# A change to a kernel

A Trainium2 kernel in raw Bass. Each change is traced through the code before it is run; then its result is given, and at the end why.

## The inputs

From the reference program:

~~~python
kernel_name = 'mk_xattn_ffn_d4_seqx_r8_f45ad8'
~~~

The reference program's inputs, by name, type and shape:

~~~text
x: float32 [4, 256, 128]
ctx_1024: float32 [4, 256, 128]
_lenS2: int32 [4]
mask_BxS2_bf1: bool [4, 256]
mask_1x1xSxS2_if1: int32 [1, 1, 256, 256]
L0_xattn_W_q: float32 [128, 128]
L0_xattn_W_k: float32 [128, 128]
L0_xattn_W_v: float32 [128, 128]
L0_xattn_W_o: float32 [128, 128]
L0_ffn_shared_w1: float32 [512, 128]
L0_ffn_shared_b1: float32 [512]
L0_ffn_shared_w2: float32 [128, 512]
L0_ffn_shared_b2: float32 [128]
L0_ffn_router_w: float32 [8, 128]
L0_ffn_router_b: float32 [8]
L0_ffn_spec_w1: float32 [8, 512, 128]
L0_ffn_spec_b1: float32 [8, 512]
L0_ffn_spec_w2: float32 [8, 128, 512]
L0_ffn_spec_b2: float32 [8, 128]
L1_xattn_wq: float32 [128, 128, 8]
L1_xattn_wk: float32 [128, 128, 8]
L1_xattn_wv: float32 [128, 128, 8]
L1_xattn_bu: float32 [128, 8]
L1_xattn_bv: float32 [128, 8]
L1_xattn_wo: float32 [128, 8, 128]
L1_xattn_pos_w: float32 [128, 128]
L1_ffn_g1: float32 [128]
L1_ffn_be1: float32 [128]
L1_ffn_mix_w: float32 [128, 128]
L1_ffn_mix_b: float32 [128]
L1_ffn_g2: float32 [128]
L1_ffn_be2: float32 [128]
L1_ffn_router_w: float32 [128, 8]
L1_ffn_w1: float32 [8, 128, 512]
L1_ffn_b1: float32 [8, 512]
L1_ffn_w2: float32 [8, 512, 128]
L1_ffn_b2: float32 [8, 128]
L2_xattn_w_q: float32 [128, 128]
L2_xattn_w_k: float32 [128, 128]
L2_xattn_w_v: float32 [128, 128]
L2_xattn_w_o: float32 [128, 128]
L2_ffn_Wr: float32 [128, 8]
L2_ffn_W1: float32 [8, 128, 512]
L2_ffn_W2: float32 [8, 512, 128]
L3_xattn_Wq: float32 [128, 128]
L3_xattn_bq: float32 [128]
L3_xattn_Wk: float32 [128, 128]
L3_xattn_bk: float32 [128]
L3_xattn_Wv: float32 [128, 128]
L3_xattn_bv: float32 [128]
L3_xattn_Wo: float32 [128, 128]
L3_xattn_bo: float32 [128]
L3_ffn_wr: float32 [128, 8]
L3_ffn_br: float32 [8]
L3_ffn_w1: float32 [8, 128, 512]
L3_ffn_b1: float32 [8, 512]
L3_ffn_w2: float32 [8, 512, 128]
L3_ffn_b2: float32 [8, 128]
~~~

## The kernel

This version passes the check below. Parts that the changes do not touch are left out, as marked.

~~~python
import concourse.bass as bass
from concourse import mybir
from contextlib import ExitStack
B, S, D = 4, 256, 128
TOK = B * S
NT = TOK // 128
F, E = 512, 8
FC = F // 128
H1 = 8
BH1 = B * H1
POS = 128
WIN = 2 * S - 1
LN_EPS = 1e-5
BIG_NEG = -float(2 ** 30)
L0_NEG = -float(2 ** 32)
L1_NEG = -3.0e38
NARROW = {"a0": (8, 16, 0.25), "a2": (16, 8, float(8 ** -0.5)), "a3": (16, 8, 1.0)}
LAYER_OF = {"a0": 0, "a2": 1, "a3": 2}
PAIRS = ((0, 0), (0, 1), (1, 0), (1, 1), (0, 2), (2, 0))
MASK_ROW = 96
ROWS = {"a0": 128, "a2": 96, "a3": 96}
FFN = {"f0": (9, 2), "f1": (8, 2), "f2": (8, 2), "f3": (8, 1)}
def build(nc, A, out):
    fp32, bf16, i32, u8 = mybir.dt.float32, mybir.dt.bfloat16, mybir.dt.int32, mybir.dt.uint8
    fp32r = mybir.dt.float32r
    ALU, ACT, AX = mybir.AluOpType, mybir.ActivationFunctionType, mybir.AxisListType
    ctx = ExitStack()
    with ctx:
        def sb(name, shape, dt=fp32):
            return ctx.enter_context(nc.sbuf_tensor(name, shape, dt))
        made = {}
        def sem(name):
            if name not in made:
                made[name] = ctx.enter_context(nc.semaphore(name.replace(".", "_")))
            return made[name]
        narrow = {k: B * h for k, (h, _, _) in NARROW.items()}
        COUNTS = {n: [("a0", c("a0")), ("a2", c("a2")), ("a3", c("a3"))] for n, c in {
# ... lines 38 to 53 left out
        def at(key, name, v):
            base = 0
            for k, total in COUNTS[name]:
                if k == key:
                    assert 0 < v <= total, (key, name, v)
                    return sem(name), base + v
                base += total
            raise KeyError(key)
        def on_act(i):
            return i % 4 == 2
        def probs_in_sbuf(key, i):
            return at(key, "pta", (i + 2) // 4) if on_act(i) else at(key, "pte", i + 1 - (i + 2) // 4)
        arena = -(-nc.sbuf_base // 32) * 32
        sb("arena", [128, 4096])
        def place(name, at_byte, shape, dt=fp32):
            return nc.alloc_sbuf_tensor_at(name, shape, dt, offset=arena + at_byte)
        x = sb("x_res", [128, NT, D])
        xn = place("xn", 0, [128, NT, D])
        xm = sb("xm", [128, NT, D])
        nT = [place("nT0", 4096, [128, TOK]), sb("nT1", [128, TOK])]
        cx = sb("cx", [128, NT, D])
        cT = sb("cT", [128, TOK])
        W = sb("W", [128, 9, 2 * F])
# ... lines 77 to 79 left out
        P = [place(f"P{i}", 8192 + 2048 * i, [128, 2, S]) for i in range(2)]
        PTs = [place(f"PTs{i}", 12288 + 2048 * i, [128, 2, S]) for i in range(2)]
# ... lines 82 to 89 left out
        QT = sb("QT", [128, TOK])
        KT = sb("KT", [128, TOK])
# ... lines 92 to 129 left out
        ST = big[:, 10240:18432].rearrange("p (c n q) -> p c n q", c=2, n=BH1)
        Va = late[:, 0:4096].rearrange("p (t h w) -> p t h w", t=NT, w=32)
        hid = [late[:, 4096 + 2048 * i:6144 + 2048 * i].rearrange("p (c t) -> p c t", c=FC) for i in range(2)]
        PTs.append(late[:, 4096:4608].rearrange("p (c q) -> p c q", c=2))
        wide = late[:, :].rearrange("p (w h m) -> p w h m", w=8, h=H1)
        WQT, WKT, WVT, WO = (wide[:, i] for i in range(4))
        AQK, CVO = WQT, WVT
        WQ = xm
        QF = late[:, 7168:8192].rearrange("p (s t) -> p s t", s=2)
        PWf = QT
        PW = [KT[:, 256 * i:256 * (i + 1)].bitcast(bf16) for i in range(3)]
        QR = [Os[i][:, :] for i in range(2)]
        GT = [att[i][:, 0, :] for i in range(2)]
        nL, nH = (place(n, 4096 * i, [128, TOK], fp32r) for i, n in enumerate(("nL", "nH")))
        wH, wL = ([place(f"{n}{i}", o + 2048 * i, [128, F], fp32r) for i in range(2)] for n, o in (("wH", 8192), ("wL", 12288)))
        scratch = nc.dram_tensor("parts_scratch", [2, 128, 3, TOK], bf16, kind="Internal").ap()
        bank = [ctx.enter_context(nc.psum_tensor(f"bank{i}", [128, 512], fp32)) for i in range(8)]
        M = [6, 7]
        PVB = [4, 5, M[1]]
        block = ctx.enter_context(nc.Block())
        SMALL = 16 * 16
        nexp = lambda key: FFN[key][0]
        ORDER = ["a0", "f0", "a1", "f1", "a2", "f2", "a3", "f3"]
        NEXT = {"f1": "a2", "f2": "a3"}
        KV_STEP = {"f1": 8, "f2": 5}
        def bias_step(key, hf):
            return 5 if (key, hf) == ("f1", 0) else 3
        AFTER = dict(zip(ORDER, ORDER[1:]))
        SLOTLOAD = {"f0": 1, "f1": 2, "f2": 3, "f3": 4}
        def x_ready(eng, key, hf=1):
            n = len(ORDER) if key == "out" else ORDER.index(key)
            if n == 0:
                eng.wait_ge(sem("ld.x"), 16)
# ... lines 163 to 166 left out
            else:
                eng.wait_ge(*at(ORDER[n - 1], "x", 2 * (hf + 1)))
        loads = {"ld.ctx": 16, "ld.x": 16, "ld.aw": 16, "ld.small": 16 * 18}
        @block.sync
        def _(sp):
            sp.dma_start(cx[:, :, :], A["ctx"].rearrange("(t p) d -> p t d", p=128)).then_inc(sem("ld.ctx"), 16)
            sp.dma_start(x[:, :, :], A["x"].rearrange("(t p) d -> p t d", p=128)).then_inc(sem("ld.x"), 16)
            sp.dma_start(aw[:, :, :], A["aw"].rearrange("w i o -> i w o")).then_inc(sem("ld.aw"), 16)
            def expert(key, e):
                prev = {"f1": "f0", "f2": "f1", "f3": "f2"}.get(key)
                if prev and e < FFN[prev][0]:
                    sp.wait_ge(*at(prev, "down", FFN[prev][0] + e + 1))
                sp.dma_start(W[:, e, 0:F], A[f"{key}.w1"][e]).then_inc(sem(f"w.slot{e}"), 16)
                sp.dma_start(W[:, e, F:2 * F].rearrange("p (c d) -> p c d", c=FC),
                             A[f"{key}.w2"][e].rearrange("(c p) d -> p c d", p=128)).then_inc(sem(f"w.slot{e}"), 16)
# ... lines 182 to 194 left out
            for dst, src in small:
                sp.dma_start(dst, src).then_inc(sem("ld.small"), 16)
            loads["ld.small"] = 16 * len(small)
            def stack(key, side, half=None):
# ... lines 199 to 242 left out
        def _(pool):
            chain = [0]
            def link(ins):
                chain[0] += 1
                ins.then_inc(sem("pool.chain"), 1)
                pool.wait_ge(sem("pool.chain"), chain[0])
# ... lines 249 to 266 left out
            def layer_norm_rstd(name):
                ts = slice(4 * int(name[-1]), 4 * int(name[-1]) + 4)
                pool.wait_ge(*at(name, "mv", 1))
                link(pool.tensor_scalar(rstd[:, ts], mv[:, ts, 1], LN_EPS, None, ALU.add))
                pool.tensor_tensor(rstd[:, ts], rstd[:, ts], half[:, ts], ALU.pow).then_inc(sem("rstd"), 1)
                pool.wait_ge(*at(name, "rstd", 1))
            for name in norms:
# ... lines 274 to 280 left out
        def _(dve):
            chain = [0]
            v = nc.vector
            def link(ins):
                chain[0] += 1
                ins.then_inc(sem("dve.chain"), 1)
                dve.wait_ge(sem("dve.chain"), chain[0])
            def norm_stats(key, hf, src):
                n = norms.index(f"{key}.{hf}")
                if n:
                    dve.wait_ge(*at(norms[n - 1], "xn", 4))
                for t in range(4 * hf, 4 * hf + 4):
                    ins = v.bn_stats(stats[:, t, :], src[:, t, :])
                link(ins)
                for t in range(4 * hf, 4 * hf + 4):
                    ins = v.bn_aggr(mv[:, t, :], stats[:, t, :])
                ins.then_inc(sem("mv"), 1)
            def norm_apply(key, hf, src, dst):
                dve.wait_ge(*at(f"{key}.{hf}", "rstd", 1))
                for t in range(4 * hf, 4 * hf + 4):
                    v.tensor_scalar(dst[:, t, :], src[:, t, :], mv[:, t, 0:1], rstd[:, t:t + 1],
                                    ALU.subtract, ALU.mult).then_inc(sem("xn"), 1)
            def query_parts(key, hf):
                dve.wait_ge(sem("st.w"), 16 * (3 * LAYER_OF[key] + 1))
                dve.wait_ge(*at(key, "qt", hf + 1))
                split(QT, slice(512 * hf, 512 * (hf + 1)), "qp")
            def row(i, n=NT):
                return rows[:, i:i + 1, :].broadcast_to([128, n, D])
# ... lines 309 to 326 left out
            ins.then_inc(sem("c.masks"), 1)
            def split(src, cols, done):
                f, (p0, p1, p2) = src[:, cols], (parts[:, c, cols] for c in range(3))
                link(v.tensor_copy(p0, f))
                link(v.tensor_tensor(f, f, p0, ALU.subtract))
                link(v.tensor_copy(p1, f))
                v.tensor_tensor(p2, f, p1, ALU.subtract).then_inc(sem(done), 1)
            def keys_parts(key):
                n = LAYER_OF[key]
                dve.wait_ge(*at(key, "kt", 2))
                if n:
                    dve.wait_ge(sem("st.w"), 16 * 3 * n)
                split(KT, slice(0, TOK), "kp")
# ... lines 340 to 354 left out
            def attention(key):
                H, d, _ = NARROW[key]
                G = H // 4
# ... lines 358 to 368 left out
                def evacuate(i):
                    dve.wait_ge(*at(key, "T", i + 1))
                    if i >= 3:
                        dve.wait_ge(*at(key, "pv", i - 2))
                    v.tensor_copy(PTs[i % 3][:, :, :], bank[2 + i % 2][:, :].rearrange("p (c q) -> p c q", c=2))\
                        .then_inc(sem("pte"), 1)
# ... lines 375 to 390 left out
                def residual(b):
                    dve.wait_ge(*at(key, "out", b + 1))
                    xs = x[:, 2 * b:2 * b + 2, :]
                    ins = v.tensor_tensor(xs, xs, bank[M[0]][:, 0:256].rearrange("p (t d) -> p t d", t=2), ALU.add)
                    if key == "a3":
                        link(ins)
                        ins = v.tensor_tensor(xs, xs, row(6, 2), ALU.add)
                    ins.then_inc(sem("x"), 1)
# ... lines 399 to 421 left out
            def split_input(key, hf):
                cols = slice(512 * hf, 512 * (hf + 1))
                dve.wait_ge(*at(f"{'f1n' if key == 'f1' else key}.{hf}", "nT", 1))
                link(v.tensor_copy(nH[:, cols], nT[1][:, cols]))
                v.tensor_tensor(nL[:, cols], nT[1][:, cols], nH[:, cols].bitcast(fp32), ALU.subtract).then_inc(sem("np"), 1)
            def split_weights(key, u):
                e = u % FFN[key][0]
# ... lines 429 to 432 left out
                else:
                    before = ORDER[ORDER.index(key) - 1]
                    dve.wait_ge(*at(before, "pv", narrow[before]))
                dve.wait_ge(sem(f"w.slot{e}"), 32 * SLOTLOAD[key] if e < 8 else 32)
                link(v.tensor_copy(wH[u % 2][:, :], W[:, e, 0:F]))
                v.tensor_tensor(wL[u % 2][:, :], W[:, e, 0:F], wH[u % 2][:, :].bitcast(fp32), ALU.subtract).then_inc(sem("wp"), 1)
            def router(key, hf):
                nE, keep = FFN[key]
                ts = slice(4 * hf, 4 * hf + 4)
                n = [4, E]
                lgh, exh, selh, combh = lg[:, ts, :], ex[:, ts, :], sel[:, ts, :], comb[:, ts, 0:E]
                tmaxh, tsumh = tmax[:, ts], tsum[:, ts]
                ca, cb = cmp_a[:, ts], cmp_b[:, ts]
                dve.wait_ge(*at(key, "lg", hf + 1))
                src = bank[M[0]][:, 0:4 * E].rearrange("p (t e) -> p t e", e=E)
                if key in ("f0", "f3"):
                    r = int(key == "f3")
                    v.tensor_tensor(lgh, src, rb[:, r:r + 1, :].broadcast_to([128, 4, E]), ALU.add).then_inc(sem("lgc"), 1)
                else:
                    v.tensor_copy(lgh, src).then_inc(sem("lgc"), 1)
                dve.wait_ge(*at(key, "lgc", hf + 1))
                if keep == 2:
                    link(v.tensor_reduce(tmaxh, lgh, AX.X, ALU.max))
                    v.tensor_tensor(exh, lgh, tmaxh.unsqueeze(2).broadcast_to([128, 4, E]), ALU.subtract).then_inc(sem("d"), 1)
                other = lgh.unsqueeze(2).broadcast_to([128, 4, E, E])
                own = lgh.unsqueeze(3).broadcast_to([128, 4, E, E])
                v.tensor_tensor(ca, other, own, ALU.is_gt)
                link(v.tensor_tensor(cb, other, own, ALU.is_equal))
                link(v.tensor_tensor(cb, cb, lowert[:, :, :].unsqueeze(1).broadcast_to([128, 4, E, E]), ALU.mult))
                link(v.tensor_tensor(ca, ca, cb, ALU.add))
                link(v.tensor_reduce(selh, ca, AX.X, ALU.add))
                if keep == 1:
                    v.tensor_scalar(combh, selh, float(keep), None, ALU.is_lt).then_inc(sem("comb"), 1)
                    return
                link(v.tensor_scalar(selh, selh, float(keep), None, ALU.is_lt))
                dve.wait_ge(*at(key, "ex", hf + 1))
                if key == "f1":
                    link(v.tensor_reduce(tsumh, exh, AX.X, ALU.add))
                link(v.tensor_tensor(selh, selh, exh, ALU.mult))
                if key != "f1":
                    link(v.tensor_reduce(tsumh, selh, AX.X, ALU.add))
                link(v.reciprocal(tsumh, tsumh))
                v.tensor_tensor(combh, selh, tsumh.unsqueeze(2).broadcast_to([128, 4, E]), ALU.mult).then_inc(sem("comb"), 1)
            def position_windows():
                dve.wait_ge(sem("ld.pos"), 16)
                pw = PWf[:, 0:WIN]
                res = big[:, 10240:10240 + WIN]
                link(v.tensor_copy(PW[0][:, 0:WIN], pw))
                link(v.tensor_tensor(res, pw, PW[0][:, 0:WIN], ALU.subtract))
                link(v.tensor_copy(PW[1][:, 0:WIN], res))
                v.tensor_tensor(PW[2][:, 0:WIN], res, PW[1][:, 0:WIN], ALU.subtract).then_inc(sem("a1.pw"), 1)
            def ffn(key):
                nE, keep = FFN[key]
                nxt = AFTER.get(key)
                split_weights(key, 0)
                split_weights(key, 1)
                if key != "f1":
                    x_ready(dve, key, 1)
                    norm_stats(key, 1, x)
                    norm_apply(key, 1, x, xn)
                for u in range(2 * nE):
                    hf, e = divmod(u, nE)
                    if u + 2 < 2 * nE:
                        split_weights(key, u + 2)
                    if key == "f1" and u in (0, 1, 2, 4, 5):
                        inner_layer(1, (0, 1, 2, 4, 5).index(u))
                    if u == (6 if key == "f1" else 3):
                        split_input(key, 1)
                    if u == (7 if key == "f1" else 2):
                        router(key, 1)
                    dve.wait_ge(*at(key, "comb", hf + 1))
                    dve.wait_ge(*at(key, "down", u + 1))
                    if u:
                        dve.wait_ge(*at(key, "acc", u))
                    if e == bias_step(key, hf) + 2 and key != "f2":
                        dve.wait_ge(*at(key, "b2a", hf + 1))
                    for i in range(4):
                        t = 4 * hf + i
                        ins = v.scalar_tensor_tensor(x[:, t, :], bank[4 + u % 2][:, 128 * i:128 * (i + 1)], comb[:, t, e:e + 1],
                                                     x[:, t, :], ALU.mult, ALU.add)
                    ins.then_inc(sem("acc"), 1)
                    if e == bias_step(key, hf) + 1 and key != "f2":
                        dve.wait_ge(*at(key, "acc", u + 1))
                        dve.wait_ge(*at(key, "b2", hf + 1))
                        xs = x[:, 4 * hf:4 * hf + 4, :]
                        v.tensor_tensor(xs, xs, bank[M[1]][:, :].rearrange("p (t d) -> p t d", t=4), ALU.add)\
                            .then_inc(sem("b2a"), 1)
                    if key == "f0" and u == 2 * nE - 3:
                        position_windows()
                    if u == KV_STEP.get(key, 99) + 1:
                        keys_parts(NEXT[key])
                    if u == KV_STEP.get(key, 99) + 2:
                        values(NEXT[key])
                    if u == nE and nxt:
                        x_ready(dve, nxt, 0)
                        norm_stats(nxt, 0, x)
                    if u == nE + 1 and nxt:
                        norm_apply(nxt, 0, x, xn)
                    if u == nE + 4 and nxt in NARROW:
                        query_parts(nxt, 0)
            def wide_attention():
                x_ready(dve, "a1", 1)
                norm_stats("a1", 1, x)
                norm_apply("a1", 1, x, xn)
                for qh in range(2):
                    for h in range(H1):
                        k = qh * H1 + h
                        dve.wait_ge(sem("a1.qf"), k + 1)
                        parts = [q.rearrange("p q (b h) -> p b q h", h=H1)[:, :, :, h] for q in Q1]
                        qs = QF[:, k % 2, :].rearrange("p (b q) -> p b q", b=B)
                        rs = P[k % 2][:, :, :].rearrange("p c (b q) -> p (c b) q", q=128)
                        link(v.tensor_tensor(rs, qs, parts[0], ALU.subtract))
                        link(v.tensor_copy(parts[1], rs))
                        v.tensor_tensor(parts[2], rs, parts[1], ALU.subtract).then_inc(sem("a1.q"), 1)
                    for u in range(16):
                        n = qh * 16 + u
                        qb, c = divmod(u, 2)
                        dve.wait_ge(sem("a1.S"), n + 1)
                        if u == 0 and qh:
                            dve.wait_ge(sem("a1.T0"), 32)
                        v.tensor_tensor(ST[:, c, :, 16 * qb:16 * qb + 16].rearrange("p n q -> p q n"),
                                        bank[n % 4][:, :].rearrange("p (q n) -> p q n", n=BH1),
                                        m1bh[:, c:c + 1, :].broadcast_to([128, 16, BH1]), ALU.add).then_inc(sem("a1.st"), 1)
                    def head_max(i):
                        dve.wait_ge(sem("a1.T0"), i + 1)
                        v.tensor_reduce(r1[:, i % 4:i % 4 + 1], bank[i % 2][:, 0:256], AX.X, ALU.max, negate=True)\
                            .then_inc(sem("a1.nm"), 1)
                    def head_scale(i):
                        dve.wait_ge(sem("a1.e"), i + 1)
                        link(v.reciprocal(r2[:, i % 4:i % 4 + 1], r2[:, i % 4:i % 4 + 1]))
                        p = P[i % 2][:, 0, :]
                        v.tensor_scalar(p, p, r2[:, i % 4:i % 4 + 1], None, ALU.mult).then_inc(sem("a1.p"), 1)
                    def head_out(i):
                        dve.wait_ge(sem("a1.G"), i + 1)
                        if i >= 2:
                            dve.wait_ge(sem("a1.o"), i - 1)
                        v.tensor_copy(GT[i % 2], bank[4 + i % 2][:, 0:128]).then_inc(sem("a1.g"), 1)
                    i0 = qh * 32
                    for i in range(32 + 5):
                        if i < 32:
                            head_max(i0 + i)
                        if 1 <= i <= 32:
                            head_scale(i0 + i - 1)
                        if 3 <= i <= 34:
                            head_out(i0 + i - 3)
                        if i >= 11 + 1 and (i - 12) % 8 == 0 and (i - 12) // 8 < B:
                            b = (i - 12) // 8
                            dve.wait_ge(sem("a1.o"), i0 + 8 * b + 8)
                            t = 2 * b + qh
                            v.tensor_tensor(x[:, t, :], x[:, t, :], bank[6 + b % 2][:, 0:128], ALU.add).then_inc(sem("x"), 1)
            def inner_layer(hf, stage):
                ts = slice(4 * hf, 4 * hf + 4)
                if stage == 0:
                    x_ready(dve, "f1", hf)
                    norm_stats("f1", hf, x)
                elif stage == 1:
                    norm_apply("f1", hf, x, xn)
                    dve.wait_ge(*at(f"f1.{hf}", "xn", 4))
                    norm_stats("f1b", hf, xn)
                elif stage == 2:
                    norm_apply("f1b", hf, xn, xm)
                    dve.wait_ge(*at(f"f1b.{hf}", "xn", 4))
                    link(v.tensor_tensor(xm[:, ts, :], xm[:, ts, :], row(0, 4), ALU.mult))
                    v.tensor_tensor(xm[:, ts, :], xm[:, ts, :], row(1, 4), ALU.add).then_inc(sem("f1.n"), 1)
                    dve.wait_ge(sem("f1.n"), hf + 1)
                    link(v.tensor_tensor(xn[:, ts, :], xn[:, ts, :], xm[:, ts, :], ALU.add))
                    link(v.tensor_tensor(xn[:, ts, :], xn[:, ts, :], row(2, 4), ALU.add))
                elif stage == 3:
                    dve.wait_ge(sem("f1.mix"), hf + 1)
                    v.tensor_tensor(xm[:, ts, :], xn[:, ts, :], bank[M[1]][:, :].rearrange("p (t d) -> p t d", t=4), ALU.add)\
                        .then_inc(sem("f1.m"), 1)
                    dve.wait_ge(sem("f1.m"), hf + 1)
                    norm_stats("f1c", hf, xm)
                    link(v.tensor_tensor(x[:, ts, :], x[:, ts, :], xm[:, ts, :], ALU.add))
                elif stage == 4:
                    norm_apply("f1c", hf, xm, xn)
                    dve.wait_ge(*at(f"f1c.{hf}", "xn", 4))
                    link(v.tensor_tensor(xn[:, ts, :], xn[:, ts, :], row(3, 4), ALU.mult))
                    v.tensor_tensor(xn[:, ts, :], xn[:, ts, :], row(4, 4), ALU.add).then_inc(sem("f1.n2"), 1)
            for key in ORDER:
                if key in NARROW:
                    attention(key)
                elif key == "a1":
                    wide_attention()
                else:
                    if key == "f1":
                        for stage in range(5):
                            inner_layer(0, stage)
                        split_input(key, 0)
                        router(key, 0)
                    ffn(key)
        @block.scalar
        def _(act):
            a = nc.scalar
            def copy_T(key, hf, dst):
                act.wait_ge(*at(f"{key}.{hf}", "tr", 1))
                a.activation(dst[:, 512 * hf:512 * (hf + 1)], bank[M[hf if key == "ctx" else 0]][:, :], ACT.Copy).then_inc(sem("nT"), 1)
            def queries(key, hf):
                scale = NARROW[key][2]
                act.wait_ge(*at(key, "q", hf + 1))
                qt = QT[:, 512 * hf:512 * (hf + 1)]
                if key == "a3":
                    ins = a.activation(qt, bank[M[1 - hf]][:, :], ACT.Identity, bias=qkb[:, 0:1])
                else:
                    ins = a.activation(qt, bank[M[1 - hf]][:, :], ACT.Copy, scale=scale)
                ins.then_inc(sem("qt"), 1)
            def router(key, hf):
                if FFN[key][1] == 2:
                    act.wait_ge(*at(key, "d", hf + 1))
                    exh = ex[:, 4 * hf:4 * hf + 4, :]
                    a.activation(exh, exh, ACT.Exp).then_inc(sem("ex"), 1)
            copy_T("ctx", 0, cT)
            copy_T("ctx", 1, cT)
            act.wait_ge(sem("ld.small"), SMALL)
            def project(key):
# ... lines 648 to 655 left out
            def attention(key):
                H, d, scale = NARROW[key]
                n = B * H
                if key == "a0":
                    project(key)
                    copy_T(key, 0, nT[0])
                    queries(key, 0)
                ffn_key = AFTER[key]
                for i in range(n + 17):
                    if i < n:
                        act.wait_ge(*at(key, "nm", i + 1))
                        if i >= 2:
                            act.wait_ge(*at(key, "T", i - 1))
                        for t in range(2):
                            ins = a.activation(P[i % 2][:, t, :], bank[i % 2][:, 256 * t:256 * (t + 1)], ACT.Exp,
                                               bias=negmax[:, i % 4, t:t + 1])
                        ins.then_inc(sem("e"), 1)
                    if 2 <= i <= n + 1 and on_act(i - 2):
                        act.wait_ge(*at(key, "T", i - 1))
                        if i >= 5:
                            act.wait_ge(*at(key, "pv", i - 4))
                        a.activation(PTs[(i - 2) % 3][:, :, :], bank[2 + i % 2][:, :].rearrange("p (c q) -> p c q", c=2), ACT.Copy)\
                            .then_inc(sem("pta"), 1)
                    if i >= 8 and (i - 8) % 4 == 0 and (i - 8) // 4 < n // 4:
                        g = (i - 8) // 4
                        act.wait_ge(*at(key, "pv", 4 * g + 4))
                        if g >= 2:
                            act.wait_ge(*at(key, "ot", g - 1))
                        a.activation(Os[g % 2][:, :], bank[PVB[g % 3]][:, 0:256], ACT.Copy).then_inc(sem("oe"), 1)
                    if i >= H + 10 and (i - H - 10) % H == 0 and (i - H - 10) // H < B:
                        b = (i - H - 10) // H
                        act.wait_ge(*at(key, "attT", b + 1))
                        if b >= 2:
                            act.wait_ge(*at(key, "out", b - 1))
                        a.activation(attT[b % 2][:, :], bank[6][:, 0:256], ACT.Copy).then_inc(sem("ate"), 1)
                    if i == 5:
                        copy_T(key, 1, nT[0])
                    if i == 7:
                        queries(key, 1)
                    if i == 2 * H + 17:
                        copy_T(ffn_key, 0, nT[1])
                    if i == 2 * H + 18:
                        router(ffn_key, 0)
            def wide_weights(i):
                act.wait_ge(sem("a1.pre"), i + 1)
                if i < 4:
                    dst = (AQK, CVO)[i // 2][:, 4 * (i % 2):4 * (i % 2) + 4, :]
                    ins = a.activation(dst, bank[M[i % 2]][:, :].rearrange("p (h m) -> p h m", h=4), ACT.Copy)
                else:
                    ins = a.activation(bst[:, 0, :], bank[M[0]][:, 0:H1], ACT.Copy, scale=float(D) ** -0.5)
                ins.then_inc(sem("a1.w"), 1)
            def ffn(key, nTk):
                nE, keep = FFN[key]
                bi = {"f0": 0, "f1": 1, "f3": 2}.get(key)
                func = {"f0": ACT.Gelu_apprx_tanh, "f1": ACT.Silu, "f2": ACT.Relu, "f3": ACT.Gelu}[key]
                nxt = AFTER.get(key)
                for u in range(2 * nE):
                    hf, e = divmod(u, nE)
                    for c in range(FC):
                        act.wait_ge(*at(key, "up", FC * u + c + 1))
                        if c == 0 and u >= 2:
                            act.wait_ge(*at(key, "down", u - 1))
                        dst = hid[u % 2][:, c, :]
                        if bi is None:
                            ins = a.activation(dst, bank[c][:, :], func)
                        else:
                            ins = a.activation(dst, bank[c][:, :], func, bias=b1[:, bi, FC * e + c:FC * e + c + 1])
                        ins.then_inc(sem("h"), 1)
                    if key == "f1":
                        if u == 3:
                            copy_T("f1", 1, nT[0])
                        if u == 6:
                            copy_T("f1n", 1, nT[1])
                    elif u == 2:
                        copy_T(key, 1, nT[1])
                    if u == (7 if key == "f1" else 3):
                        router(key, 1)
                    if e == bias_step(key, hf) + 1 and key != "f2":
                        act.wait_ge(*at(key, "cT", hf + 1))
                        a.activation(combT[0:nE, 512 * hf:512 * (hf + 1)], bank[M[1]][0:nE, :], ACT.Copy)\
                            .then_inc(sem("cTe"), 1)
                    if key == "f0" and 6 <= u < 11:
                        wide_weights(u - 6)
                    if u == KV_STEP.get(key, 99) + 1:
                        project(NEXT[key])
                    if u == nE + 3 and nxt:
                        copy_T(nxt, 0, nT[0])
                    if u == nE + 4 and nxt in NARROW:
                        queries(nxt, 0)
            def wide_attention():
                scale = float(D) ** -0.5
                act.wait_ge(sem("a1.w"), 5)
                copy_T("a1", 1, nT[0])
                for qh in range(2):
                    for m in range(2 * H1):
                        h = m % H1
                        act.wait_ge(sem("a1.t"), 2 * H1 * qh + m + 1)
                        src = bank[4 + m % 4][:, :].rearrange("p (b q) -> p b q", b=B)
                        if m < H1:
                            k = qh * H1 + h
                            if k >= 2:
                                act.wait_ge(sem("a1.q"), k - 1)
                            if m == 0 and qh:
                                act.wait_ge(sem("a1.S"), 16)
                            a.activation(QF[:, k % 2, :], bank[4 + m % 4][:, :], ACT.Identity,
                                         bias=bst[:, 1, h:h + 1], scale=scale)
                            a.activation(Q1[0].rearrange("p q (b h) -> p b q h", h=H1)[:, :, :, h], src, ACT.Identity,
                                         bias=bst[:, 1, h:h + 1], scale=scale).then_inc(sem("a1.qf"), 1)
                        else:
                            a.activation(T1.rearrange("p q (b h) -> p b q h", h=H1)[:, :, :, h], src, ACT.Identity,
                                         bias=bst[:, 0, h:h + 1], scale=scale).then_inc(sem("a1.te"), 1)
                    i0 = qh * 32
                    for j in range(33):
                        i = i0 + j
                        if j < 32:
                            act.wait_ge(sem("a1.nm"), i + 1)
                            if i >= 2:
                                act.wait_ge(sem("a1.T1"), i - 1)
                            elif i == 0:
                                act.wait_ge(sem("a1.q"), 8)
                            a.activation(P[i % 2][:, 0, :], bank[i % 2][:, 0:256], ACT.Exp, bias=r1[:, i % 4:i % 4 + 1],
                                         accum_out=r2[:, i % 4:i % 4 + 1]).then_inc(sem("a1.e"), 1)
                        if j >= 1:
                            k = i - 1
                            act.wait_ge(sem("a1.T1"), k + 1)
                            if k >= 2:
                                act.wait_ge(sem("a1.G"), k - 1)
                            a.activation(PTs[k % 2][:, 0, :], bank[2 + k % 2][:, 0:256], ACT.Copy).then_inc(sem("a1.pte"), 1)
            for key in ORDER:
                if key in NARROW:
                    attention(key)
                elif key == "a1":
                    wide_attention()
                else:
                    if key == "f1":
                        copy_T("f1", 0, nT[0])
                        copy_T("f1n", 0, nT[1])
                        router(key, 0)
                    ffn(key, nT[1])
        @block.tensor
        def _(pe):
            mm, tr = nc.tensor.matmul, nc.tensor.transpose
            reader = {}
            def take(k):
                if k in reader:
                    pe.wait_ge(*reader.pop(k))
                return bank[k]
            def turn(key, hf, src, ready):
                k = M[hf if key == "ctx" else 0]
                dst = take(k)
                for i in range(4):
                    t = 4 * hf + i
                    pe.wait_ge(*ready(t))
                    ins = tr(dst[:, 128 * i:128 * (i + 1)], src[:, t, :], ident[:, :])
                ins.then_inc(sem("tr"), 1)
                reader[k] = at(f"{key}.{hf}", "nT", 1)
            def turn_norm(key, hf):
                turn(key, hf, xn, lambda t: at(f"{key}.{hf}", "xn", t - 4 * hf + 1))
            def queries(key, hf):
                pe.wait_ge(*at(f"{key}.{hf}", "nT", 1))
                dst = take(M[1 - hf])
                mm(dst[:, :], aw[:, 4 * LAYER_OF[key], :], nT[0][:, 512 * hf:512 * (hf + 1)], start=True, stop=True).then_inc(sem("q"), 1)
                reader[M[1 - hf]] = at(key, "qt", hf + 1)
            def logits(key, hf):
                nTk = nT[1]
                pe.wait_ge(sem("ld.small"), SMALL)
                pe.wait_ge(*at(f"{'f1n' if key == 'f1' else key}.{hf}", "nT", 1))
                dst = take(M[0])
                for i in range(4):
                    t = 4 * hf + i
                    ins = mm(dst[:, E * i:E * (i + 1)], nTk[:, 128 * t:128 * (t + 1)], rw[:, int(key[1]), :], start=True, stop=True)
                ins.then_inc(sem("lg"), 1)
                reader[M[0]] = at(key, "lgc", hf + 1)
            pe.wait_ge(sem("c.ident"), 1)
            turn("ctx", 0, cx, lambda t: (sem("ld.ctx"), 16))
            turn("ctx", 1, cx, lambda t: (sem("ld.ctx"), 16))
            pe.wait_ge(sem("ld.aw"), 16)
            pe.wait_ge(*at("ctx.1", "nT", 1))
            def keys(key):
                w = 4 * LAYER_OF[key]
                for c in range(2):
                    dst = take(M[c])
                    mm(dst[:, :], aw[:, w + 1, :], cT[:, 512 * c:512 * (c + 1)], start=True, stop=True).then_inc(sem("k"), 1)
                    reader[M[c]] = at(key, "kt", c + 1)
            def values(key):
                w = 4 * LAYER_OF[key]
                for c in range(2):
                    dst = take(M[c])
                    for i in range(4):
                        t = 4 * c + i
                        ins = mm(dst[:, 128 * i:128 * (i + 1)], cT[:, 128 * t:128 * (t + 1)], aw[:, w + 2, :], start=True, stop=True)
                    ins.then_inc(sem("v"), 1)
                    reader[M[c]] = at(key, "va", c + 1)
            def attention(key):
                H, d, _ = NARROW[key]
                G = H // 4
                n = B * H
                w = 4 * LAYER_OF[key]
                R = ROWS[key]
# ... lines 855 to 873 left out
                    ins.then_inc(sem("S"), 1)
                    reader[i % 2] = at(key, "e", i + 1)
                def transpose_p(i):
                    pe.wait_ge(*at(key, "e", i + 1))
                    dst = take(2 + i % 2)
                    for c in range(2):
                        for t in range(2):
                            ins = tr(dst[:, 256 * c + 128 * t:256 * c + 128 * (t + 1)], P[i % 2][:, t, 128 * c:128 * (c + 1)], ident[:, :])
                    ins.then_inc(sem("T"), 1)
                    reader[2 + i % 2] = probs_in_sbuf(key, i)
# ... lines 884 to 894 left out
                def token_major(g):
                    pe.wait_ge(*at(key, "oe", g + 1))
                    for t in range(2):
                        ins = tr(bank[PVB[g % 3]][:, 256 + 128 * t:384 + 128 * t], Os[g % 2][:, 128 * t:128 * (t + 1)], ident[:, :])
                    ins.then_inc(sem("ot"), 1)
                    reader[PVB[g % 3]] = at(key, "att", g + 1)
                def out_transpose(b):
                    pe.wait_ge(*at(key, "att", G * (b + 1)))
                    dst = take(M[0])
                    for t in range(2):
                        ins = tr(dst[:, 128 * t:128 * (t + 1)], att[b % 2][:, t, :], ident[:, :])
                    ins.then_inc(sem("attT"), 1)
                    reader[M[0]] = at(key, "ate", b + 1)
                def out_project(b):
                    pe.wait_ge(*at(key, "ate", b + 1))
                    dst = take(M[0])
                    for t in range(2):
                        ins = mm(dst[:, 128 * t:128 * (t + 1)], attT[b % 2][:, 128 * t:128 * (t + 1)], aw[:, w + 3, :], start=True, stop=True)
                    ins.then_inc(sem("out"), 1)
                    reader[M[0]] = at(key, "x", b + 1)
# ... lines 915 to 975 left out
                def weights_turned(hf):
                    pe.wait_ge(*at(key, "comb", hf + 1))
                    dst = take(M[1])
                    for i in range(4):
                        ins = tr(dst[0:nE, 128 * i:128 * (i + 1)], comb[:, 4 * hf + i, 0:nE], ident[:, :])
                    ins.then_inc(sem("cT"), 1)
                    reader[M[1]] = at(key, "cTe", hf + 1)
                def biases(hf):
                    dst = take(M[1])
                    for i in range(4):
                        t = 4 * hf + i
                        ins = mm(dst[:, 128 * i:128 * (i + 1)], combT[0:nE, 128 * t:128 * (t + 1)],
                                 b2[0:nE, {"f0": 0, "f1": 1, "f3": 2}[key], :], start=True, stop=True)
                    ins.then_inc(sem("b2"), 1)
                    reader[M[1]] = at(key, "b2a", hf + 1)
# ... lines 991 to 1012 left out
                    if u == nE + 2 and nxt:
                        turn_norm(nxt, 0)
                    if u == nE + 3 and nxt in NARROW:
                        queries(nxt, 0)
            def inner_layer(hf, stage):
                if stage == 0:
                    turn("f1", hf, xm, lambda t: (sem("f1.n"), hf + 1))
                elif stage == 1:
                    pe.wait_ge(*at(f"f1.{hf}", "nT", 1))
                    dst = take(M[1])
                    for i in range(4):
                        t = 4 * hf + i
                        ins = mm(dst[:, 128 * i:128 * (i + 1)], nT[0][:, 128 * t:128 * (t + 1)], mixw[:, :], start=True, stop=True)
                    ins.then_inc(sem("f1.mix"), 1)
                    reader[M[1]] = (sem("f1.m"), hf + 1)
                else:
                    turn("f1n", hf, xn, lambda t: (sem("f1.n2"), hf + 1))
            def wide_attention():
                turn_norm("a1", 1)
                pe.wait_ge(*at("a1.1", "nT", 1))
                xq = nT[0][:, :].rearrange("p (b s q) -> p b s q", b=B, s=2)
                for qh in range(2):
                    for m in range(2 * H1):
                        h = m % H1
                        k = qh * H1 + h
                        kb = 4 + m % 4
                        dst = take(kb)
                        mm(dst[:, :].rearrange("p (b q) -> p b q", b=B), (WQ, AQK)[m // H1][:, h, :], xq[:, :, qh, :],
                           start=True, stop=True).then_inc(sem("a1.t"), 1)
                        reader[kb] = (sem("a1.te" if m >= H1 else "a1.qf"), k + 1)
                    pe.wait_ge(sem("a1.te"), 8 * (qh + 1))
                    def content(u):
                        n = qh * 16 + u
                        qb, c = divmod(u, 2)
                        dst = take(n % 4)[:, :].rearrange("p (q n) -> p q n", n=BH1)
                        for b in range(B):
                            mm(dst[:, :, H1 * b:H1 * (b + 1)], cT[:, S * b + 128 * c:S * b + 128 * (c + 1)],
                               T1[:, 16 * qb:16 * qb + 16, H1 * b:H1 * (b + 1)], start=b == 0, stop=False, skip_group_check=True)
                    for u in range(4):
                        content(u)
                    pe.wait_ge(sem("a1.q"), 8 * (qh + 1))
                    pe.wait_ge(sem("a1.pw"), 1)
                    for u in range(16):
# ... lines 1056 to 1065 left out
                        ins.then_inc(sem("a1.S"), 1)
                        reader[n % 4] = (sem("a1.st"), n + 1)
                    pe.wait_ge(sem("a1.st"), 16 * (qh + 1))
                    def scores_q(i, j):
                        b, h = divmod(j, H1)
                        dst = take(i % 2)
                        for c in range(2):
                            ins = tr(dst[:, 128 * c:128 * (c + 1)], ST[:, c, j, :], ident[:, :])
                        ins.then_inc(sem("a1.T0"), 1)
                        reader[i % 2] = (sem("a1.e"), i + 1)
                    def probs_t(i, j):
                        pe.wait_ge(sem("a1.p"), i + 1)
                        dst = take(2 + i % 2)
                        for c in range(2):
                            ins = tr(dst[:, 128 * c:128 * (c + 1)], P[i % 2][:, 0, 128 * c:128 * (c + 1)], ident[:, :])
                        ins.then_inc(sem("a1.T1"), 1)
                        reader[2 + i % 2] = (sem("a1.pte"), i + 1)
                    def probs_ctx(i, j):
                        b = j // H1
                        pe.wait_ge(sem("a1.pte"), i + 1)
                        dst = take(4 + i % 2)
                        for c in range(2):
                            ins = mm(dst[:, 0:128], cx[:, 2 * b + c, :], PTs[i % 2][:, 0, 128 * c:128 * (c + 1)], start=c == 0, stop=c == 1)
                        ins.then_inc(sem("a1.G"), 1)
                        reader[4 + i % 2] = (sem("a1.g"), i + 1)
                    def out_head(i, j):
                        b, h = divmod(j, H1)
                        pe.wait_ge(sem("a1.g"), i + 1)
                        dst = take(6 + b % 2) if h == 0 else bank[6 + b % 2]
                        mm(dst[:, 0:128], GT[i % 2], CVO[:, h, :], start=h == 0, stop=h == H1 - 1).then_inc(sem("a1.o"), 1)
                        if h == H1 - 1:
                            reader[6 + b % 2] = at("a1", "x", B * qh + b + 1)
                    i0 = qh * 32
                    for j in range(32 + 4):
                        if j < 32:
                            scores_q(i0 + j, j)
                        if 2 <= j <= 33:
                            probs_t(i0 + j - 2, j - 2)
                        if 3 <= j <= 34:
                            probs_ctx(i0 + j - 3, j - 3)
                        if 4 <= j <= 35:
                            out_head(i0 + j - 4, j - 4)
            for key in ORDER:
                if key in NARROW:
                    attention(key)
                elif key == "a1":
                    wide_attention()
                else:
                    if key == "f1":
                        for stage in range(3):
                            inner_layer(0, stage)
                        logits(key, 0)
                    ffn(key, nT[1])
def kernel(**inputs):
    import numpy as np
    import concourse.bacc as bacc
    from concourse.bass_utils import run_bass_kernel_spmd
    g = {k: np.asarray(v) for k, v in inputs.items()}
    T = lambda a, *p: np.ascontiguousarray(np.transpose(a, p or None))
    row = np.arange(WIN) - (S - 1) + POS // 2
    row = np.clip(np.where(row < 0, row + POS, row), 0, POS - 1)
    cols = lambda a: np.ascontiguousarray(a.reshape(-1, 128).T)
    aw = []
    for n in ("L0_xattn_W_", "L2_xattn_w_", "L3_xattn_W"):
        aw += [T(g[n + s]) for s in "qkvo"]
    a = {
        "x": g["x"].reshape(TOK, D), "ctx": g["ctx_1024"].reshape(TOK, D), "lens": g["_lenS2"],
        "mask1": np.ascontiguousarray(g["mask_BxS2_bf1"].reshape(2 * B, 128).T).view(np.uint8),
        "mask2": g["mask_1x1xSxS2_if1"].reshape(S, S),
        "aw": np.stack(aw),
        "qkb": T(np.stack([g["L3_xattn_bq"], g["L3_xattn_bk"]])),
        "rows": np.stack([g["L1_ffn_g1"], g["L1_ffn_be1"], g["L1_ffn_mix_b"], g["L1_ffn_g2"], g["L1_ffn_be2"],
                          g["L3_xattn_bv"], g["L3_xattn_bo"]]),
        "rb": np.stack([g["L0_ffn_router_b"], g["L3_ffn_br"]]),
        "rw": np.stack([T(g["L0_ffn_router_w"]), g["L1_ffn_router_w"], g["L2_ffn_Wr"], g["L3_ffn_wr"]]),
        "mixw": g["L1_ffn_mix_w"],
        "bu": g["L1_xattn_bu"], "bv": g["L1_xattn_bv"],
        "a1.wqT": T(g["L1_xattn_wq"], 1, 2, 0), "a1.wkT": T(g["L1_xattn_wk"], 1, 2, 0),
        "a1.wvT": T(g["L1_xattn_wv"], 1, 2, 0), "a1.wo": g["L1_xattn_wo"], "a1.wq": T(g["L1_xattn_wq"], 0, 2, 1),
        "a1.pos": T(g["L1_xattn_pos_w"][row]),
        "f0.w1": np.concatenate([T(g["L0_ffn_spec_w1"], 0, 2, 1), T(g["L0_ffn_shared_w1"])[None]]),
        "f0.w2": np.concatenate([T(g["L0_ffn_spec_w2"], 0, 2, 1), T(g["L0_ffn_shared_w2"])[None]]),
        "f0.b1": cols(np.concatenate([g["L0_ffn_spec_b1"], g["L0_ffn_shared_b1"][None]])),
        "f0.b2": np.concatenate([g["L0_ffn_spec_b2"], g["L0_ffn_shared_b2"][None]]),
        "f1.w1": g["L1_ffn_w1"], "f1.w2": g["L1_ffn_w2"], "f1.b1": cols(g["L1_ffn_b1"]), "f1.b2": g["L1_ffn_b2"],
        "f2.w1": g["L2_ffn_W1"], "f2.w2": g["L2_ffn_W2"],
        "f3.w1": g["L3_ffn_w1"], "f3.w2": g["L3_ffn_w2"], "f3.b1": cols(g["L3_ffn_b1"]), "f3.b2": g["L3_ffn_b2"],
    }
    nc = bacc.Bacc("TRN2", target_bir_lowering=False, num_devices=1)
    arrays, handles = {}, {}
    for name, v in a.items():
        dram = "in_" + name.replace(".", "_")
        arrays[dram] = np.ascontiguousarray(v)
        handles[name] = nc.dram_tensor(dram, v.shape, mybir.dt.from_np(v.dtype), kind="ExternalInput").ap()
    o = nc.dram_tensor("out_x", (TOK, D), mybir.dt.float32, kind="ExternalOutput").ap()
    build(nc, handles, o)
    r = run_bass_kernel_spmd(nc, [arrays], core_ids=[0])
    return r.results[0]["out_x"].reshape(B, S, D)
~~~

## The check

Each version is built for the chip and then run in the instruction-level simulator with its race detector on. The run must end, and the outputs must be finite and agree with the reference within bounds. A version can fail by a data race, a semaphore race, a deadlock, NaN or inf, wrong values, a read of memory that it has not written, or a refusal by the build. The simulator fills memory that was never written with NaN and refuses most reads of bytes that still belong to an earlier tile.

## Change 1, to the kernel above

~~~diff
--- before.py
+++ after.py
@@ -146,6 +146,10 @@
         bank = [ctx.enter_context(nc.psum_tensor(f"bank{i}", [128, 512], fp32)) for i in range(8)]
         M = [6, 7]
         PVB = [4, 5, M[1]]
+        def bank_of(name, usual):
+            return 7 if name in ("f1.0", "f1n.0") else M[usual]
+        def out_bank(qh, b):
+            return 6 if qh else 6 + b % 2
         block = ctx.enter_context(nc.Block())
         SMALL = 16 * 16
         nexp = lambda key: FFN[key][0]
@@ -444,7 +448,7 @@
                 tmaxh, tsumh = tmax[:, ts], tsum[:, ts]
                 ca, cb = cmp_a[:, ts], cmp_b[:, ts]
                 dve.wait_ge(*at(key, "lg", hf + 1))
-                src = bank[M[0]][:, 0:4 * E].rearrange("p (t e) -> p t e", e=E)
+                src = bank[bank_of(f"{key}.{hf}", 0)][:, 0:4 * E].rearrange("p (t e) -> p t e", e=E)
                 if key in ("f0", "f3"):
                     r = int(key == "f3")
                     v.tensor_tensor(lgh, src, rb[:, r:r + 1, :].broadcast_to([128, 4, E]), ALU.add).then_inc(sem("lgc"), 1)
@@ -579,7 +583,9 @@
                             b = (i - 12) // 8
                             dve.wait_ge(sem("a1.o"), i0 + 8 * b + 8)
                             t = 2 * b + qh
-                            v.tensor_tensor(x[:, t, :], x[:, t, :], bank[6 + b % 2][:, 0:128], ALU.add).then_inc(sem("x"), 1)
+                            v.tensor_tensor(x[:, t, :], x[:, t, :], bank[out_bank(qh, b)][:, 0:128], ALU.add).then_inc(sem("x"), 1)
+                        if qh and i in (21, 23, 25, 30, 32):
+                            inner_layer(0, (21, 23, 25, 30, 32).index(i))
             def inner_layer(hf, stage):
                 ts = slice(4 * hf, 4 * hf + 4)
                 if stage == 0:
@@ -599,7 +605,7 @@
                     link(v.tensor_tensor(xn[:, ts, :], xn[:, ts, :], row(2, 4), ALU.add))
                 elif stage == 3:
                     dve.wait_ge(sem("f1.mix"), hf + 1)
-                    v.tensor_tensor(xm[:, ts, :], xn[:, ts, :], bank[M[1]][:, :].rearrange("p (t d) -> p t d", t=4), ALU.add)\
+                    v.tensor_tensor(xm[:, ts, :], xn[:, ts, :], bank[bank_of(f"f1.{hf}", 1)][:, :].rearrange("p (t d) -> p t d", t=4), ALU.add)\
                         .then_inc(sem("f1.m"), 1)
                     dve.wait_ge(sem("f1.m"), hf + 1)
                     norm_stats("f1c", hf, xm)
@@ -616,8 +622,6 @@
                     wide_attention()
                 else:
                     if key == "f1":
-                        for stage in range(5):
-                            inner_layer(0, stage)
                         split_input(key, 0)
                         router(key, 0)
                     ffn(key)
@@ -626,7 +630,7 @@
             a = nc.scalar
             def copy_T(key, hf, dst):
                 act.wait_ge(*at(f"{key}.{hf}", "tr", 1))
-                a.activation(dst[:, 512 * hf:512 * (hf + 1)], bank[M[hf if key == "ctx" else 0]][:, :], ACT.Copy).then_inc(sem("nT"), 1)
+                a.activation(dst[:, 512 * hf:512 * (hf + 1)], bank[bank_of(f"{key}.{hf}", hf if key == "ctx" else 0)][:, :], ACT.Copy).then_inc(sem("nT"), 1)
             def queries(key, hf):
                 scale = NARROW[key][2]
                 act.wait_ge(*at(key, "q", hf + 1))
@@ -781,6 +785,8 @@
                             if k >= 2:
                                 act.wait_ge(sem("a1.G"), k - 1)
                             a.activation(PTs[k % 2][:, 0, :], bank[2 + k % 2][:, 0:256], ACT.Copy).then_inc(sem("a1.pte"), 1)
+                        if qh and j == 27:
+                            copy_T("f1", 0, nT[0])
             for key in ORDER:
                 if key in NARROW:
                     attention(key)
@@ -788,7 +794,6 @@
                     wide_attention()
                 else:
                     if key == "f1":
-                        copy_T("f1", 0, nT[0])
                         copy_T("f1n", 0, nT[1])
                         router(key, 0)
                     ffn(key, nT[1])
@@ -801,7 +806,7 @@
                     pe.wait_ge(*reader.pop(k))
                 return bank[k]
             def turn(key, hf, src, ready):
-                k = M[hf if key == "ctx" else 0]
+                k = bank_of(f"{key}.{hf}", hf if key == "ctx" else 0)
                 dst = take(k)
                 for i in range(4):
                     t = 4 * hf + i
@@ -820,12 +825,13 @@
                 nTk = nT[1]
                 pe.wait_ge(sem("ld.small"), SMALL)
                 pe.wait_ge(*at(f"{'f1n' if key == 'f1' else key}.{hf}", "nT", 1))
-                dst = take(M[0])
+                k = bank_of(f"{key}.{hf}", 0)
+                dst = take(k)
                 for i in range(4):
                     t = 4 * hf + i
                     ins = mm(dst[:, E * i:E * (i + 1)], nTk[:, 128 * t:128 * (t + 1)], rw[:, int(key[1]), :], start=True, stop=True)
                 ins.then_inc(sem("lg"), 1)
-                reader[M[0]] = at(key, "lgc", hf + 1)
+                reader[k] = at(key, "lgc", hf + 1)
             pe.wait_ge(sem("c.ident"), 1)
             turn("ctx", 0, cx, lambda t: (sem("ld.ctx"), 16))
             turn("ctx", 1, cx, lambda t: (sem("ld.ctx"), 16))
@@ -1019,12 +1025,13 @@
                     turn("f1", hf, xm, lambda t: (sem("f1.n"), hf + 1))
                 elif stage == 1:
                     pe.wait_ge(*at(f"f1.{hf}", "nT", 1))
-                    dst = take(M[1])
+                    k = bank_of(f"f1.{hf}", 1)
+                    dst = take(k)
                     for i in range(4):
                         t = 4 * hf + i
                         ins = mm(dst[:, 128 * i:128 * (i + 1)], nT[0][:, 128 * t:128 * (t + 1)], mixw[:, :], start=True, stop=True)
                     ins.then_inc(sem("f1.mix"), 1)
-                    reader[M[1]] = (sem("f1.m"), hf + 1)
+                    reader[k] = (sem("f1.m"), hf + 1)
                 else:
                     turn("f1n", hf, xn, lambda t: (sem("f1.n2"), hf + 1))
             def wide_attention():
@@ -1091,10 +1098,10 @@
                     def out_head(i, j):
                         b, h = divmod(j, H1)
                         pe.wait_ge(sem("a1.g"), i + 1)
-                        dst = take(6 + b % 2) if h == 0 else bank[6 + b % 2]
+                        dst = take(out_bank(qh, b)) if h == 0 else bank[out_bank(qh, b)]
                         mm(dst[:, 0:128], GT[i % 2], CVO[:, h, :], start=h == 0, stop=h == H1 - 1).then_inc(sem("a1.o"), 1)
                         if h == H1 - 1:
-                            reader[6 + b % 2] = at("a1", "x", B * qh + b + 1)
+                            reader[out_bank(qh, b)] = at("a1", "x", B * qh + b + 1)
                     i0 = qh * 32
                     for j in range(32 + 4):
                         if j < 32:
@@ -1105,6 +1112,8 @@
                             probs_ctx(i0 + j - 3, j - 3)
                         if 4 <= j <= 35:
                             out_head(i0 + j - 4, j - 4)
+                        if qh and j in (26, 29, 33):
+                            inner_layer(0, (26, 29, 33).index(j))
             for key in ORDER:
                 if key in NARROW:
                     attention(key)
@@ -1112,8 +1121,6 @@
                     wide_attention()
                 else:
                     if key == "f1":
-                        for stage in range(3):
-                            inner_layer(0, stage)
                         logits(key, 0)
                     ffn(key, nT[1])
 def kernel(**inputs):
~~~

### Trace

1. Hunks, in order.
   - New `bank_of` (7 for "f1.0" and "f1n.0", otherwise `M[usual]`) and `out_bank` (6 for all b when qh=1).
   - DVE `router`: source bank through `bank_of`.
   - DVE `wide_attention`: output add reads `out_bank`; stages 0 to 4 of `inner_layer(0, ..)` at i = 21, 23, 25, 30, 32 of qh=1.
   - DVE stage 3: bank through `bank_of`. The five stages before `split_input` are removed.
   - ACT `copy_T`: bank through `bank_of`; `copy_T("f1",0,nT[0])` moves to j=27.
   - PE `turn`, `logits`, mix stage and `out_head`: banks renamed; stages 0 to 2 move to j = 26, 29, 33.

2. Do writers and readers agree on banks?
   - f1.0 turn: PE 7, ACT `bank_of("f1.0",0)` 7. Mix: PE 7, DVE 7. f1n.0 turn: PE 7, ACT 7. Logits f1.0: PE 7, DVE 7.
   - Half 1: "f1.1" gives turn 6, mix 7, logits 6, as before. "ctx.1" gives `M[1]`=7 on PE and ACT. "f2.0" and the others give 6.
   - `reader[k]` follows the same index in each, so the names agree.

3. Who holds bank 7 in qh=1? The head loop uses `kb = 4 + m % 4`; m=3 pops the qh=0 b=3 entry, x count 4, and the last entry, m=15, is a1.te 16. Scores use 0 to 3, `probs_t` 2 and 3, `probs_ctx` 4 and 5, `out_head` 6. At j=26 `take(7)` waits a1.te 16. The chain in bank 7 is then turn, nT f1.0, mix, f1.m, turn, nT f1n.0, logits, lgc. Each overwrite is preceded by its reader's increment, so no bank conflict arises there.

4. Does the single output bank 6 stall?
   - b=1 starts in `out_head(8)` at PE j=12 and waits x count 5, which DVE adds at i=12.
   - DVE i=12 needs T0 of 12 (PE j=12, first), e of 11 (ACT j=11), G of 9 (`probs_ctx(9)`, PE j=12, before `out_head(8)`) and a1.o of head 7 (PE j=11).
   - ACT's copy 9, which `probs_ctx(9)` needs, waits T1 10 from PE j=11. All precede the wait.
   - b=2 at j=20 takes x 6 from i=20; b=3 at j=28 takes x 7 from i=28. DVE i=28 needs e of 27, given in ACT j=27 before that trip's copy and `copy_T`. No cycle.

5. Is x ready at i=21? `t = 2 * b + qh`: tiles 0 and 2 come in qh=0, tiles 1 and 3 at i=12 and i=20 of qh=1. Half 0 is complete at a1 x count 6. Stage 0 calls `x_ready(dve, "f1", 0)`, whose a1 branch may lie in the omitted lines; a wait for 8 there would stop DVE before its own later increments at i=28 and 36, while 6 would pass. The printed call carries a half argument, but the value is not visible and cannot decide the matter.

6. Do the moved writes overwrite live data?
   - Stage 1 writes xn tiles 0 to 3. Their last reader was the a1 turn, whose result passed through nT, the head matmuls and a1.qf, which DVE waits to 16.
   - Stage 2 writes xm, and `WQ = xm`. The last WQ matmul is m=7 of qh=1; ACT waits its a1.t and raises a1.qf 16, which DVE saw before the score loop. Closed.
   - ACT j=27 writes nT[0] columns 0 to 511; `xq` is read by matmuls whose a1.t ACT itself waited to 32.
   - xn is arena bytes 0 to 4095 and nT0 4096 to 8191; P and PTs start at 8192 and are untouched. Other placements are left out.

7. The stage handshake, by trip.
   - DVE i=25 ends with f1.n 1; its waits are T0 26, e 25, G 23 and a1.o 21, all from PE j=25 or earlier, plus Pool's rstd. PE j=26 then turns xm.
   - ACT j=27 first waits T1 27 for copy 26, which PE gives at j=28 through `probs_t(26)`; that needs p 27 from DVE i=27, and PE j=28 also needs x 7, shown free in step 4. Then `copy_T` sees f1.0's tr.
   - PE j=29 waits nT f1.0 after scores 29 and `probs_t(27)`; ACT needs nothing later than j=28 for it. f1.mix follows.
   - DVE i=30 waits f1.mix 1; its other needs, T0 31, e 30, G 28 and a1.o 26, come from PE j=30 or earlier. PE j=30 needs p 29 from DVE i=29, and that e from ACT j=28. No cycle.
   - DVE i=32 ends with f1.n2; it needs e 32 and G 30 (PE j=32). PE j=33 needs p 32, g 30, f1.n2, all from i=32.
   - ACT j=32 waits T1 32, raised in PE j=33 before the turn. PE j=34 and 35 finish with g 31 and 32 from i=33 and 34.

8. Are shared counters still in order? mv, xn and rstd keep the sequence a1.1, f1.0, f1b.0, f1c.0 on DVE and Pool. tr and nT keep a1.1, f1.0, f1n.0. `norm_stats` for f1.0 waits the previous norm's xn, already complete. a1's x increments remain b-ordered; stage 3 adds into x without touching that count. dve.chain and its Python counter are local to DVE. The Pool gating between norms is partly unseen.

9. Same-engine hazards on DVE: `link` or an explicit wait separates stage 1's xn from its statistics, stage 2's two affine steps, and stage 3's xm from its readers (f1.m). Heads use r1, r2, P and GT, disjoint by name from stats, mv, rstd, xn and xm. Stage 3 rewrites tiles 0 to 3; the adds at i=28 and 36 touch tiles 5 and 7. The Trainium skill warns that a same-engine read after write needs a semaphore; these pairs have one.

10. What did the removed block's waits protect? DVE's wait on f1.mix used to follow all of PE's wide attention, ahead of `split_weights` (which writes wH and wL over P and PTs). Now that wait falls at j=29, while P is read until j=33 and PTs until j=34. DVE at i=36 waits a1.o `i0 + 32`, raised by `out_head(31)` after both reads, so the cover stands. `split_input` writes nH over nT0 and nL over xn; it waits f1n.0's nT, which follows the mix matmul and the f1n turn.

11. After the loop and `logits` of f1 half 0, reader[6] is a1 x 8 and reader[7] is lgc; the next `take` of each waits it. ACT's f1n copy and its exp in `router` keep their order.

12. Printed dependencies close. The riskiest new access is DVE's xm write at i=25 over WQ, closed by `dve.wait_ge(sem("a1.qf"), k + 1)`. The remaining doubt is the unseen count in `x_ready`, where 8 would hang. The forecast is a pass.

Verdict before the run: it passes the check (chance of passing: 71 in 100).

### Result

The version passed the check.

## Why change 1 passed

A near version failed with a data race:

~~~text
PsumBankConflict: PSUM bank conflict (core 0): DVE READ(bank4) and the earlier PE WRITE(bank4) both use PSUM bank 4, partitions 0-31, and nothing orders them: the earlier instruction is PE instruction #2520 and engine DVE is only synchronized with PE instructions through #2514.
Prior Instruction I-8637 :  PE Matmult out=[dt.float32@bank4_set+256:[[512, 128], [1, 128]]] in=[dt.float32@PTs1_54_set+128:[[512, 128], [1, 128]], dt.float32@cx_set+128:[[1024, 128], [1, 128]]] start_tensor_calc=False stop_tensor_calc=True tile_size=(128, 128) tile_position=(0, 0)  update:S[a1_G]++1
[cut]
~~~

From that version to this one:

~~~diff
--- before.py
+++ after.py
@@ -148,5 +148,7 @@
         PVB = [4, 5, M[1]]
         def bank_of(name, usual):
-            return 5 if name in ("f1.0", "f1n.0") else M[usual]
+            return 7 if name in ("f1.0", "f1n.0") else M[usual]
+        def out_bank(qh, b):
+            return 6 if qh else 6 + b % 2
         block = ctx.enter_context(nc.Block())
         SMALL = 16 * 16
@@ -569,5 +571,5 @@
                         if i >= 2:
                             dve.wait_ge(sem("a1.o"), i - 1)
-                        v.tensor_copy(GT[i % 2], bank[4][:, 256 * (i % 2):256 * (i % 2) + 128]).then_inc(sem("a1.g"), 1)
+                        v.tensor_copy(GT[i % 2], bank[4 + i % 2][:, 0:128]).then_inc(sem("a1.g"), 1)
                     i0 = qh * 32
                     for i in range(32 + 5):
@@ -582,5 +584,5 @@
                             dve.wait_ge(sem("a1.o"), i0 + 8 * b + 8)
                             t = 2 * b + qh
-                            v.tensor_tensor(x[:, t, :], x[:, t, :], bank[6 + b % 2][:, 0:128], ALU.add).then_inc(sem("x"), 1)
+                            v.tensor_tensor(x[:, t, :], x[:, t, :], bank[out_bank(qh, b)][:, 0:128], ALU.add).then_inc(sem("x"), 1)
                         if qh and i in (21, 23, 25, 30, 32):
                             inner_layer(0, (21, 23, 25, 30, 32).index(i))
@@ -1089,18 +1091,16 @@
                         b = j // H1
                         pe.wait_ge(sem("a1.pte"), i + 1)
-                        dst = take(4)[:, 256 * (i % 2):256 * (i % 2) + 128] if i % 32 == 0 else bank[4][:, 256 * (i % 2):256 * (i % 2) + 128]
-                        if i >= 2:
-                            pe.wait_ge(sem("a1.g"), i - 1)
+                        dst = take(4 + i % 2)
                         for c in range(2):
-                            ins = mm(dst, cx[:, 2 * b + c, :], PTs[i % 2][:, 0, 128 * c:128 * (c + 1)], start=c == 0, stop=c == 1)
+                            ins = mm(dst[:, 0:128], cx[:, 2 * b + c, :], PTs[i % 2][:, 0, 128 * c:128 * (c + 1)], start=c == 0, stop=c == 1)
                         ins.then_inc(sem("a1.G"), 1)
-                        reader[4] = (sem("a1.g"), i + 1)
+                        reader[4 + i % 2] = (sem("a1.g"), i + 1)
                     def out_head(i, j):
                         b, h = divmod(j, H1)
                         pe.wait_ge(sem("a1.g"), i + 1)
-                        dst = take(6 + b % 2) if h == 0 else bank[6 + b % 2]
+                        dst = take(out_bank(qh, b)) if h == 0 else bank[out_bank(qh, b)]
                         mm(dst[:, 0:128], GT[i % 2], CVO[:, h, :], start=h == 0, stop=h == H1 - 1).then_inc(sem("a1.o"), 1)
                         if h == H1 - 1:
-                            reader[6 + b % 2] = at("a1", "x", B * qh + b + 1)
+                            reader[out_bank(qh, b)] = at("a1", "x", B * qh + b + 1)
                     i0 = qh * 32
                     for j in range(32 + 4):
~~~

The risk is in how the bank is freed. The early turns and mix of f1 half 0 need a PSUM bank while the qh=1 heads still run. This version gets it from the output projection: `return 6 if qh else 6 + b % 2` leaves bank 7 to `bank_of`, and `dst = take(4 + i % 2)` keeps consecutive head contexts in banks 4 and 5.

The near version freed bank 5 instead, by packing both contexts into halves of bank 4. Its wait before matmul i was `pe.wait_ge(sem("a1.g"), i - 1)`, which covers the copy of head i-2 only. DVE's `head_out(i)` waits `a1.G` for i+1, so PE may already be writing head i+1 in the other half. The message shows that pair's shape: a PE write at `bank4_set+256` with `PTs1`, an odd head, incrementing `a1_G`, against a DVE read of bank 4; likely the copy of the preceding even head. Disjoint columns do not help: the rule, in the message and the Trainium skill's PSUM page, is per bank and quadrant.

Here, reuse of bank 6 by the next b waits `at("a1", "x", B * qh + b + 1)`, DVE's add of the previous b.

On a chip. No chip run of this version is shown, and a pass in the simulator leaves that open.

The trace in hindsight. The forecast was right. Steps 3 and 4 decided it: one owner per bank, and a single output bank that does not stall.

Step 7 is false where it lets e 25 and e 30 come from PE: ACT's exponentials raise `a1.e`, e 25 at ACT j=24 and e 30 at ACT j=29. Both come early enough, so its conclusion of no cycle stands.

Step 10 is false in "that wait falls at j=29": f1.mix is raised by PE at j=29, but DVE waits for it at i=30.

Step 5 left `x_ready` open on omitted lines; the pass settles that it does not hang. Step 8 left Pool's order partly unseen; the race-free run settles that for the simulator.

To carry over. When work is moved early into a PSUM bank freed by packing or sharing, check per bank and quadrant, not per column, that each engine's read of the packed or shared bank is ordered against the next matmul into that bank.
